# A change to a kernel

A Trainium2 kernel in Tile for eight cores. Each change is traced through the code before it is run; then its result is given, and at the end why.

## The inputs

From the reference program:

~~~python
kernel_name = 'mk_macaron_d2_jaxref_r8_523bbe'
~~~

The reference program's inputs, by name, type and shape, before any split over the cores:

~~~text
L0_attn_x: bfloat16 [2, 1024, 256]
L0_attn_w_qkv: bfloat16 [768, 256]
L0_attn_w_proj: bfloat16 [256, 256]
L0_ffn_w_fc: bfloat16 [640, 256]
L0_ffn_w_proj: bfloat16 [256, 640]
L1_attn_wq: bfloat16 [256, 256]
L1_attn_wk: bfloat16 [256, 64]
L1_attn_wv: bfloat16 [256, 64]
L1_attn_wo: bfloat16 [256, 256]
L1_ffn_w1: bfloat16 [1024, 256]
L1_ffn_b1: bfloat16 [1024]
L1_ffn_w2: bfloat16 [256, 1024]
L1_ffn_b2: bfloat16 [256]
~~~

## The kernel

This version passes the check below.

~~~python
import concourse.bass as bass
from concourse import mybir
F32 = mybir.dt.float32
BF = mybir.dt.bfloat16
I32 = mybir.dt.int32
ALU = mybir.AluOpType
ACT = mybir.ActivationFunctionType
AX = mybir.AxisListType
def input_shard_spec():
    return {}
def kernel(tc, ins, outs):
    nc = tc.nc
    out = outs[0]
    with (
        tc.sbuf_pool(name="const", bufs=1) as cpool,
        tc.sbuf_pool(name="work", bufs=2) as wpool,
        tc.psum_pool(name="psum", bufs=1) as pp,
    ):
        Kernel(tc, nc, ins, out, cpool, wpool, pp).run()
class Kernel:
    def __init__(self, tc, nc, ins, out, cpool, wpool, pp):
        self.tc, self.nc, self.ins, self.out = tc, nc, ins, out
        self.c, self.w, self.pp = cpool, wpool, pp
    def ct(self, shape, dt, name):
        return self.c.tile(shape, dt, name=name)
    def wt(self, shape, dt, name, bufs=2):
        return self.w.tile(shape, dt, name=name, tag=name, bufs=bufs)
    def big(self, shape, dt=F32):
        return self.pp.tile(shape, dt, name="big", tag="big", bufs=2)
    def st(self, shape, dt=F32):
        return self.pp.tile(shape, dt, name="st", tag="st", bufs=2)
    def pv(self, shape, dt=F32):
        return self.pp.tile(shape, dt, name="pv", tag="pv", bufs=1)
    def misc(self, shape, dt=F32):
        return self.pp.tile(shape, dt, name="misc", tag="misc", bufs=1)
    def run(self):
        self.loads()
        self.consts()
        self.prep_ffn0()
        self.prep_l0attn()
        xa = [self.ffn0(self.x1[t], f"xa{t}") for t in range(2)]
        self.prep_l0proj()
        yT = self.ct([128, 2, 16, 2, 8], BF, "yT")
        for t in range(2):
            self.attn0(t, xa[t], yT)
        xb = [self.ffn0(self.x2[t], f"xb{t}") for t in range(2)]
        self.prep_ffn1()
        self.prep_l1attn()
        x = []
        for t in range(2):
            x2 = self.l0_proj(t, yT, xb[t])
            x3 = self.ffn0(x2, f"x3_{t}")
            x4 = self.ffn1(x3, f"x4_{t}")
            x.append(x4)
            self.kv_stage(t, x4)
        for t in range(2):
            x5 = self.attn1(t, x[t])
            x6 = self.ffn1(x5, f"x6_{t}", BF)
            self.emit_out(t, x6)
    def loads(self):
        nc = self.nc
        ins = {k: (a[:, :, :] if len(a.shape) == 3 else a[:, :] if len(a.shape) == 2 else a[:]) for k, a in self.ins.items()}
        x = ins["L0_attn_x"]
        pid = nc.sync.partition_id()
        pida = nc.scalar.partition_id()
        b, cc = pida // 4, pida % 4
        xf = x.flatten_outer_dims()
        self.x1, self.x2 = [], []
        x1 = self.ct([128, 2, 256], BF, "x1")
        nc.sync.dma_start(out=x1[:], in_=xf[bass.ds(pid * 256, 256), :].rearrange("(t p) d -> p t d", p=128))
        self.wfc = self.ct([128, 5, 256], BF, "wfc")
        nc.scalar.dma_start(out=self.wfc[:], in_=ins["L0_ffn_w_fc"].rearrange("(n p) d -> p n d", p=128))
        self.wpr = self.ct([128, 2, 640], BF, "wpr")
        nc.sync.dma_start(out=self.wpr[:], in_=ins["L0_ffn_w_proj"].rearrange("(n p) d -> p n d", p=128))
        self.wqkv = self.ct([128, 6, 256], BF, "wqkv")
        nc.scalar.dma_start(out=self.wqkv[:], in_=ins["L0_attn_w_qkv"].rearrange("(n p) d -> p n d", p=128))
        xv = x.rearrange("b (i c t) d -> b c i t d", c=4, t=16)
        x2 = self.ct([128, 2, 256], BF, "x2")
        for t in range(2):
            src = xv[bass.ds(b, 1), bass.ds(cc, 1), t * 8 : (t + 1) * 8]
            for i in range(8):
                nc.scalar.dma_start(out=x2[16 * i : 16 * (i + 1), t, :], in_=src[0, 0, i])
        self.x1 = [x1[:, t, :] for t in range(2)]
        self.x2 = [x2[:, t, :] for t in range(2)]
        self.wp0 = self.ct([128, 2, 256], BF, "wp0")
        nc.sync.dma_start(out=self.wp0[:], in_=ins["L0_attn_w_proj"].rearrange("(n p) d -> p n d", p=128))
        self.w1 = self.ct([128, 8, 256], BF, "w1")
        nc.sync.dma_start(out=self.w1[:], in_=ins["L1_ffn_w1"].rearrange("(n p) d -> p n d", p=128))
        self.w2 = self.ct([128, 2, 1024], BF, "w2")
        nc.sync.dma_start(out=self.w2[:], in_=ins["L1_ffn_w2"].rearrange("(n p) d -> p n d", p=128))
        self.b1 = self.ct([1, 1024], BF, "b1")
        nc.sync.dma_start(out=self.b1[:], in_=ins["L1_ffn_b1"].unsqueeze(0))
        self.b2 = self.ct([1, 256], BF, "b2")
        nc.sync.dma_start(out=self.b2[:], in_=ins["L1_ffn_b2"].unsqueeze(0))
        self.wq = self.ct([128, 2, 256], BF, "wq")
        nc.sync.dma_start(out=self.wq[:], in_=ins["L1_attn_wq"].rearrange("(n p) d -> p n d", p=128))
        self.wk = self.ct([128, 2, 64], BF, "wk")
        nc.sync.dma_start(out=self.wk[:], in_=ins["L1_attn_wk"].rearrange("(n p) d -> p n d", p=128))
        self.wv = self.ct([128, 2, 64], BF, "wv")
        nc.sync.dma_start(out=self.wv[:], in_=ins["L1_attn_wv"].rearrange("(n p) d -> p n d", p=128))
        self.wo = self.ct([64, 4, 256], BF, "wo")
        wov = ins["L1_attn_wo"].rearrange("(j h d) e -> h j d e", h=4, d=8)
        for h in range(4):
            nc.sync.dma_start(out=self.wo[:, h, :], in_=wov[h])
    def consts(self):
        nc = self.nc
        v, g = nc.vector, nc.gpsimd
        io = lambda name, shape, pat, base=0, cm=0, dt=F32: self._iota(name, shape, pat, base, cm, dt)
        pi = io("pi", [128, 1], [[0, 1]], 0, 1, I32)
        def icol(name, s1, op0, s2=None, op1=None):
            a = self.ct([128, 1], I32, name + "_i")
            if op1 is None:
                v.tensor_scalar(out=a[:], in0=pi[:], scalar1=s1, scalar2=None, op0=op0)
            else:
                v.tensor_scalar(out=a[:], in0=pi[:], scalar1=s1, scalar2=s2, op0=op0, op1=op1)
            f = self.ct([128, 1], F32, name)
            v.tensor_copy(out=f[:], in_=a[:])
            return f
        pf = self.ct([128, 1], F32, "pf")
        v.tensor_copy(out=pf[:], in_=pi[:])
        p15 = icol("p15", 15, ALU.bitwise_and)
        p31 = icol("p31", 31, ALU.bitwise_and)
        p24 = icol("p24", 24, ALU.bitwise_and)
        pd16 = icol("pd16", 4, ALU.logical_shift_right)
        p16s = icol("p16s", 16, ALU.bitwise_and, 2, ALU.logical_shift_left)
        tq = self.ct([128, 1], F32, "tq")
        v.tensor_tensor(out=tq[:], in0=p15[:], in1=p16s[:], op=ALU.add)
        def eq(name, shape, pat, col, dt=BF, scale=None):
            r = io(name + "_r", shape, pat)
            o = self.ct(shape, dt, name)
            v.tensor_scalar(out=o[:], in0=r[:], scalar1=col[:, 0:1], scalar2=None, op0=ALU.is_equal)
            return o
        self.ident = eq("ident", [128, 128], [[1, 128]], pf)
        self.maskA = eq("maskA", [128, 256], [[1, 16], [0, 16]], p15)
        self.maskU = eq("maskU", [128, 128], [[1, 8], [0, 16]], pd16)
        self.onesblk = eq("onesblk", [128, 8], [[1, 8]], pd16)
        self.iq = eq("iq", [128, 128], [[0, 4], [1, 32]], p31)
        def colmask(name, val):
            o = self.ct([128, 1], F32, name)
            v.tensor_scalar(out=o[:], in0=p24[:], scalar1=float(val), scalar2=None, op0=ALU.is_equal)
            return o
        self.mlK, self.mlQ, self.onesK = colmask("mlK", 8), colmask("mlQ", 16), colmask("onesK", 24)
        wr = io("wr", [128, 224], [[16, 7], [64, 2], [1, 16]], -48)
        pidv = nc.vector.partition_id()
        cc = pidv % 4
        self.negm = self.ct([128, 128], BF, "negm")
        v.tensor_scalar(out=self.negm[:], in0=wr[:, bass.ds(96 - cc * 32, 128)], scalar1=tq[:, 0:1], scalar2=-1e30, op0=ALU.is_gt, op1=ALU.mult)
        self.slot = (pidv // 4) * 4
        self.onesf = self.ct([128, 128], F32, "onesf")
        g.memset(self.onesf[:], 1.0)
        self.ones1 = self.ct([1, 128], BF, "ones1")
        g.memset(self.ones1[:], 1.0)
        self.nhalf = self.ct([128, 1], F32, "nhalf")
        g.memset(self.nhalf[:], -0.5)
    def _iota(self, name, shape, pat, base, cm, dt):
        t = self.ct(shape, dt, name)
        kw = {} if dt == I32 else {"allow_small_or_imprecise_dtypes": True}
        self.nc.gpsimd.iota(t[:], pattern=pat, base=base, channel_multiplier=cm, **kw)
        return t
    def absmean(self, w, n, eps, name, on_act):
        nc = self.nc
        s = self.ct([128, 1], F32, name + "_s")
        flat = w[:].rearrange("p a b -> p (a b)")
        if on_act:
            junk = self.wt([128, 2048], BF, "junk", 1)
            nc.scalar.activation(out=junk[:, : n // 128], in_=flat, func=ACT.Abs, accum_out=s[:])
        else:
            nc.vector.tensor_reduce(out=s[:], in_=flat, axis=AX.X, op=ALU.add, apply_absolute_value=True)
        ps = self.misc([128, 1])
        nc.tensor.matmul(ps[:], lhsT=self.onesf[:], rhs=s[:], start=True, stop=True)
        am = self.ct([128, 1], F32, name + "_am")
        nc.vector.tensor_scalar(out=am[:], in0=ps[:], scalar1=1.0 / n, scalar2=eps, op0=ALU.mult, op1=ALU.max)
        return am
    def ternary(self, w, am, k, name):
        nc = self.nc
        shape = list(w.shape)
        thr = self.ct([128, 2], F32, name + "_thr")
        nc.vector.tensor_scalar(out=thr[:, 0:1], in0=am[:], scalar1=k, scalar2=None, op0=ALU.mult)
        nc.vector.tensor_scalar(out=thr[:, 1:2], in0=am[:], scalar1=-k, scalar2=None, op0=ALU.mult)
        a = self.wt([128, 2048], BF, "tern_a", 1)
        b = self.wt([128, 2048], BF, "tern_b", 1)
        n = shape[1] * shape[2]
        flat = w[:].rearrange("p a b -> p (a b)")
        nc.vector.tensor_scalar(out=a[:, :n], in0=flat, scalar1=thr[:, 0:1], scalar2=None, op0=ALU.is_gt)
        nc.vector.tensor_scalar(out=b[:, :n], in0=flat, scalar1=thr[:, 1:2], scalar2=None, op0=ALU.is_lt)
        nc.vector.tensor_tensor(out=flat, in0=a[:, :n], in1=b[:, :n], op=ALU.subtract)
    def transposed(self, w, name, copy=None):
        nc = self.nc
        A, B = w.shape[1], w.shape[2]
        o = self.ct([128, B // 128, A * 128], BF, name)
        ncol = A * 128
        for kt in range(B // 128):
            ps = self.big([128, A * 128], BF) if ncol > 1024 else self.st([128, A * 128], BF)
            for a in range(A):
                nc.tensor.transpose(ps[:, a * 128 : (a + 1) * 128], w[:, a, kt * 128 : (kt + 1) * 128], self.ident[:])
            (copy or nc.scalar.copy)(out=o[:, kt, :], in_=ps[:])
        return o
    def prep_ffn0(self):
        nc = self.nc
        am1 = self.absmean(self.wfc, 640 * 256, 1e-5, "fc", False)
        am2 = self.absmean(self.wpr, 640 * 256, 1e-5, "pr", True)
        self.ternary(self.wfc, am1, 0.7, "fc")
        self.wfcT = self.transposed(self.wfc, "wfcT")
        self.ternary(self.wpr, am2, 0.7, "pr")
        self.wprT = self.transposed(self.wpr, "wprT")
        self.c0 = self.ct([128, 1], F32, "c0")
        nc.vector.tensor_scalar(out=self.c0[:], in0=am1[:], scalar1=am1[:, 0:1], scalar2=0.5, op0=ALU.mult, op1=ALU.mult)
        nc.vector.tensor_scalar(out=self.c0[:], in0=self.c0[:], scalar1=am2[:, 0:1], scalar2=None, op0=ALU.mult)
    def prep_l0attn(self):
        self.wqkvT = self.transposed(self.wqkv, "wqkvT")
        self.wqrep = self.ct([128, 2, 16, 8, 16], BF, "wqrep")
        for kt in range(2):
            self.nc.gpsimd.tensor_copy(
                out=self.wqrep[:, kt],
                in_=self.wqkvT[:, kt, 0:256].rearrange("p (i d) -> p i d", d=16).unsqueeze(2).broadcast_to([128, 16, 8, 16]),
            )
    def prep_l0proj(self):
        self.wp0T = self.transposed(self.wp0, "wp0T")
    def prep_ffn1(self):
        am1 = self.absmean(self.w1, 1024 * 256, 1e-8, "w1", True)
        am2 = self.absmean(self.w2, 1024 * 256, 1e-8, "w2", True)
        self.ternary(self.w1, am1, 0.5, "w1")
        self.ternary(self.w2, am2, 0.5, "w2")
        self.w1T = self.transposed(self.w1, "w1T")
        self.w2T = self.transposed(self.w2, "w2T")
    def prep_l1attn(self):
        nc = self.nc
        g = nc.gpsimd
        self.wqA = self.ct([128, 2, 2, 4, 4, 32], BF, "wqA")
        self.wkA = self.ct([128, 2, 2, 4, 32], BF, "wkA")
        g.memset(self.wqA[:], 0.0)
        g.memset(self.wkA[:], 0.0)
        for kt in range(2):
            for grp in range(2):
                src = self.wq[:, kt, grp * 128 : (grp + 1) * 128].rearrange("p (j h d) -> p h j d", j=4, h=4)
                srk = self.wk[:, kt, grp * 32 : (grp + 1) * 32].rearrange("p (j d) -> p j d", j=4)
                for rep in range(3):
                    g.tensor_copy(out=self.wqA[:, kt, grp, :, :, rep * 8 : rep * 8 + 8], in_=src)
                    g.tensor_copy(out=self.wkA[:, kt, grp, :, rep * 8 : rep * 8 + 8], in_=srk)
        self.wvP = self.ct([128, 2, 8, 8], BF, "wvP")
        g.tensor_copy(out=self.wvP[:], in_=self.wv[:].rearrange("p k (j d) -> p k d j", d=8))
        self.KT = self.ct([128, 2, 8, 128], BF, "KT")
        self.V = self.ct([128, 8, 72], BF, "V")
        self.Qt = [self.ct([128, 2, 512], BF, f"Qt{t}") for t in range(2)]
        self.KV = [self.ct([128, 3, 128], BF, f"KV{t}") for t in range(2)]
        self.KVall = [self.ct([128, 8, 384], BF, f"KVall{t}") for t in range(2)]
        self.Mst = [self.ct([128, 4, 128], BF, f"Mst{i}") for i in range(4)]
        for m in self.Mst:
            g.memset(m[:], 0.0)
        for t in range(2):
            g.memset(self.KV[t][64:128, 2, :], 1.0)
    def ln_T(self, x):
        nc = self.nc
        st = self.wt([128, 6], F32, "bnst")
        nc.vector.bn_stats(out=st[:], in_=x)
        mv = self.wt([128, 2], F32, "bnmv")
        nc.vector.bn_aggr(out=mv[:], in_=st[:])
        rs = self.wt([128, 2], F32, "rs")
        nc.gpsimd.tensor_scalar(out=rs[:, 0:1], in0=mv[:, 1:2], scalar1=1e-5, scalar2=None, op0=ALU.add)
        nc.gpsimd.tensor_tensor(out=rs[:, 1:2], in0=rs[:, 0:1], in1=self.nhalf[:], op=ALU.pow)
        xn = self.wt([128, 256], BF, "xn")
        nc.vector.tensor_scalar(out=xn[:], in0=x, scalar1=mv[:, 0:1], scalar2=rs[:, 1:2], op0=ALU.subtract, op1=ALU.mult)
        ps = self.misc([128, 2, 128], BF)
        for kt in range(2):
            nc.tensor.transpose(ps[:, kt, :], xn[:, kt * 128 : (kt + 1) * 128], self.ident[:])
        xnT = self.wt([128, 2, 128], BF, "xnT")
        nc.vector.tensor_copy(out=xnT[:], in_=ps[:])
        return xnT
    def ffn0(self, x, name):
        nc = self.nc
        xnT = self.ln_T(x)
        h = self.big([128, 5, 128])
        for n in range(5):
            for kt in range(2):
                nc.tensor.matmul(h[:, n, :], lhsT=self.wfcT[:, kt, n * 128 : (n + 1) * 128], rhs=xnT[:, kt, :], start=kt == 0, stop=kt == 1)
        r = self.wt([128, 5, 128], BF, "ffr")
        nc.scalar.activation(out=r[:], in_=h[:], func=ACT.Relu)
        r2 = self.wt([128, 5, 128], BF, "ffr2")
        nc.vector.tensor_tensor(out=r2[:], in0=r[:], in1=r[:], op=ALU.mult)
        y = self.st([128, 256])
        for n in range(5):
            nc.tensor.matmul(y[:], lhsT=r2[:, n, :], rhs=self.wprT[:, n, :], start=n == 0, stop=n == 4)
        xo = self.ct([128, 256], F32, name)
        nc.vector.scalar_tensor_tensor(out=xo[:], in0=y[:], scalar=self.c0[:, 0:1], in1=x, op0=ALU.mult, op1=ALU.add)
        return xo[:]
    @property
    def wprT_(self):
        return self.wprT
    def ffn1(self, x, name, odt=F32):
        nc = self.nc
        xnT = self.ln_T(x)
        h = self.big([128, 8, 128])
        for n in range(8):
            for kt in range(2):
                nc.tensor.matmul(h[:, n, :], lhsT=self.w1T[:, kt, n * 128 : (n + 1) * 128], rhs=xnT[:, kt, :], start=kt == 0, stop=False)
            nc.tensor.matmul(h[:, n, :], lhsT=self.b1[:, n * 128 : (n + 1) * 128], rhs=self.ones1[:], start=False, stop=True)
        r = self.wt([128, 8, 128], BF, "f1r")
        nc.scalar.activation(out=r[:], in_=h[:], func=ACT.Gelu)
        y = self.st([128, 256])
        for n in range(8):
            nc.tensor.matmul(y[:], lhsT=r[:, n, :], rhs=self.w2T[:, n, :], start=n == 0, stop=False)
        nc.tensor.matmul(y[:], lhsT=self.ones1[:], rhs=self.b2[:], start=False, stop=True)
        xo = self.ct([128, 256], odt, name)
        nc.vector.scalar_tensor_tensor(out=xo[:], in0=y[:], scalar=0.5, in1=x, op0=ALU.mult, op1=ALU.add)
        return xo[:]
    def attn0(self, t, xa, yT):
        nc = self.nc
        xnT = self.ln_T(xa)
        W = self.wqkvT
        kps = self.st([128, 2, 128])
        for jt in range(2):
            for kt in range(2):
                nc.tensor.matmul(kps[:, jt, :], lhsT=W[:, kt, 256 + jt * 128 : 256 + (jt + 1) * 128], rhs=xnT[:, kt, :], start=kt == 0, stop=kt == 1)
        KTt = self.wt([128, 2, 128], BF, "a0k")
        nc.scalar.copy(out=KTt[:], in_=kps[:])
        vps = self.st([128, 256])
        for kt in range(2):
            nc.tensor.matmul(vps[:], lhsT=xnT[:, kt, :], rhs=W[:, kt, 512:768], start=kt == 0, stop=kt == 1)
        Vt = self.wt([128, 16, 16], BF, "a0v")
        nc.vector.tensor_copy(out=Vt[:].rearrange("p a b -> p (a b)"), in_=vps[:])
        Vx = self.wt([128, 16, 16, 16], BF, "a0vx")
        nc.gpsimd.tensor_tensor(
            out=Vx[:],
            in0=Vt[:].unsqueeze(2).broadcast_to([128, 16, 16, 16]),
            in1=self.maskA[:].rearrange("p (a d) -> p a d", a=16).unsqueeze(1).broadcast_to([128, 16, 16, 16]),
            op=ALU.mult,
        )
        Q = self.wt([128, 16, 128], BF, "a0q")
        for half in range(2):
            qps = self.big([128, 8, 128])
            for i8 in range(8):
                i = half * 8 + i8
                for kt in range(2):
                    lhs = self.wqrep[:, kt, i].rearrange("p j d -> p (j d)")
                    nc.tensor.matmul(qps[:, i8, :], lhsT=lhs, rhs=xnT[:, kt, :], start=kt == 0, stop=kt == 1)
            nc.scalar.copy(out=Q[:, half * 8 : (half + 1) * 8, :], in_=qps[:])
        sps = self.st([128, 16, 16])
        prods = []
        for half in range(2):
            for jt in range(2):
                pr = self.wt([128, 8, 128], BF, f"a0p{half}{jt}")
                nc.vector.tensor_tensor(
                    out=pr[:],
                    in0=Q[:, half * 8 : (half + 1) * 8, :],
                    in1=KTt[:, jt, :].unsqueeze(1).broadcast_to([128, 8, 128]),
                    op=ALU.mult,
                )
                for i8 in range(8):
                    nc.tensor.matmul(sps[:, half * 8 + i8, jt * 8 : (jt + 1) * 8], lhsT=pr[:, i8, :], rhs=self.onesblk[:], start=True, stop=True)
        m = self.wt([128, 16], F32, "a0m")
        nc.vector.tensor_reduce(out=m[:], in_=sps[:], axis=AX.X, op=ALU.max)
        s = self.wt([128, 16, 16], F32, "a0s")
        nc.vector.tensor_tensor(out=s[:], in0=sps[:], in1=m[:].unsqueeze(2).broadcast_to([128, 16, 16]), op=ALU.subtract)
        e = self.wt([128, 16, 16], F32, "a0e")
        nc.scalar.activation(out=e[:], in_=s[:], func=ACT.Exp, scale=0.25)
        l = self.wt([128, 16], F32, "a0l")
        nc.vector.tensor_reduce(out=l[:], in_=e[:], axis=AX.X, op=ALU.add)
        nc.vector.reciprocal(out=l[:], in_=l[:])
        P = self.wt([128, 16, 16], BF, "a0P")
        nc.vector.tensor_tensor(out=P[:].rearrange("p j i -> p i j"), in0=e[:], in1=l[:].unsqueeze(2).broadcast_to([128, 16, 16]), op=ALU.mult)
        R = self.wt([128, 16, 8, 16], BF, "a0R")
        nc.vector.tensor_tensor(
            out=R[:],
            in0=P[:].unsqueeze(2).broadcast_to([128, 16, 8, 16]),
            in1=self.maskU[:].rearrange("p (u i) -> p u i", u=8).unsqueeze(1).broadcast_to([128, 16, 8, 16]),
            op=ALU.mult,
        )
        ops = self.st([128, 2, 8, 16])
        for half in range(2):
            for j in range(16):
                nc.tensor.matmul(
                    ops[:, half].rearrange("p u i -> p (u i)"),
                    lhsT=Vx[:, j, half * 8 : (half + 1) * 8, :].rearrange("p a d -> p (a d)"),
                    rhs=R[:, j].rearrange("p u i -> p (u i)"),
                    start=j == 0,
                    stop=j == 15,
                )
        for half in range(2):
            nc.vector.tensor_copy(out=yT[:, half, :, t, :], in_=ops[:, half].rearrange("p u i -> p i u"))
    def l0_proj(self, t, yT, xb):
        nc = self.nc
        z = self.st([128, 256])
        for half in range(2):
            nc.tensor.matmul(
                z[:],
                lhsT=yT[:, half, t * 8 : (t + 1) * 8].rearrange("p i a b -> p (i a b)"),
                rhs=self.wp0T[:, half, :],
                start=half == 0,
                stop=half == 1,
            )
        xo = self.ct([128, 256], F32, f"xc{t}")
        nc.vector.tensor_tensor(out=xo[:], in0=z[:], in1=xb, op=ALU.add)
        return xo[:]
    def kv_stage(self, t, x):
        nc, tc = self.nc, self.tc
        xnT = self.ln_T(x)
        kps = self.st([128, 3, 128])
        for grp in range(2):
            for kt in range(2):
                nc.tensor.matmul(kps[:, grp, :], lhsT=self.wkA[:, kt, grp].rearrange("p j r -> p (j r)"), rhs=xnT[:, kt, :], start=kt == 0, stop=kt == 1)
        for kt in range(2):
            nc.tensor.matmul(kps[0:64, 2, :], lhsT=self.wvP[:, kt].rearrange("p d j -> p (d j)"), rhs=xnT[:, kt, :], start=kt == 0, stop=kt == 1)
        KV = self.KV[t]
        ak = self.wt([128, 2, 128], BF, "ak")
        nc.scalar.activation(out=ak[:], in_=kps[:, 0:2, :], func=ACT.Copy, scale=self.mlK[:, 0:1])
        nc.vector.scalar_tensor_tensor(out=KV[:, 0:2, :], in0=kps[:, 0:2, :], scalar=self.onesK[:, 0:1], in1=ak[:], op0=ALU.add, op1=ALU.subtract)
        nc.scalar.copy(out=KV[0:64, 2, :], in_=kps[0:64, 2, :])
        ev = self.KVall[t]
        mine = KV[:].rearrange("p a b -> p (a b)")
        with tc.collective(replica_groups=[list(range(8))], shared_outs=[ev[:]], sems=1) as cc:
            (recv,) = cc.sems
            inc = cc.remote_dma_broadcast_einops(ev[:], mine, remote_sem=recv, repeat="R p f -> S p R f")
            cc.wait_inc(recv, inc, acquire=[ev[:]])
        for grp in range(2):
            qps = self.st([128, 4, 128])
            for h in range(4):
                for kt in range(2):
                    nc.tensor.matmul(qps[:, h, :], lhsT=self.wqA[:, kt, grp, h].rearrange("p j r -> p (j r)"), rhs=xnT[:, kt, :], start=kt == 0, stop=kt == 1)
            aq = self.wt([128, 4, 128], BF, "aq")
            nc.scalar.activation(out=aq[:], in_=qps[:], func=ACT.Copy, scale=self.mlQ[:, 0:1])
            nc.vector.tensor_tensor(
                out=self.Qt[t][:, grp].rearrange("p (g h q) -> p h g q", g=4, h=4),
                in0=qps[:].rearrange("p h (g q) -> p h g q", g=4),
                in1=aq[:].rearrange("p h (g q) -> p h g q", g=4),
                op=ALU.subtract,
            )
        for s in range(2):
            nc.vector.tensor_copy(
                out=self.KT[:, s, t * 4 : (t + 1) * 4, :].rearrange("p g (c q) -> p g c q", c=4),
                in_=ev[:, bass.ds(self.slot, 4), s * 128 : (s + 1) * 128].rearrange("p c (g q) -> p g c q", g=4),
            )
        VT = self.wt([72, 4, 128], BF, "VT")
        nc.vector.tensor_copy(
            out=VT[:].rearrange("p g (c q) -> p g c q", c=4),
            in_=ev[0:72, bass.ds(self.slot, 4), 256:384].rearrange("p c (g q) -> p g c q", g=4),
        )
        vps = self.misc([128, 4, 72], BF)
        for g in range(4):
            nc.tensor.transpose(vps[:, g, :], VT[:, g, :], self.ident[0:72, 0:72])
        nc.vector.tensor_copy(out=self.V[:, t * 4 : (t + 1) * 4, :], in_=vps[:])
    def attn1(self, t, x):
        nc = self.nc
        g0 = 4 * t
        Y = self.wt([128, 4, 2, 32], BF, "Y", 1)
        for grp in range(2):
            KT, Qt = self.KT[:, grp], self.Qt[t][:, grp]
            Mst = self.Mst[2 * t + grp]
            if t == 0:
                for g in range(4):
                    n = 128 * (g + 1)
                    for jp in range(2):
                        S = self.big([128, 2, 512])
                        for jj in range(2):
                            r = slice(32 * (2 * jp + jj), 32 * (2 * jp + jj) + 32)
                            nc.tensor.matmul(S[:, jj, 0:n], lhsT=Qt[r, g * 128 : (g + 1) * 128], rhs=KT[r, 0 : g + 1, :].rearrange("p a b -> p (a b)"), start=True, stop=False)
                            nc.tensor.matmul(S[:, jj, n - 128 : n], lhsT=self.iq[r, :], rhs=self.negm[r, :], start=False, stop=True)
                        nc.vector.tensor_reduce(
                            out=Mst[:, g, :].rearrange("p (j r) -> p j r", r=32)[:, 2 * jp : 2 * jp + 2, 24:25],
                            in_=S[:, :, 0:n], axis=AX.X, op=ALU.max, negate=True,
                        )
            else:
                for g in range(4):
                    n2 = 128 * (g + 1)
                    for j in range(4):
                        S = self.big([128, 1024])
                        r = slice(32 * j, 32 * j + 32)
                        q = Qt[r, g * 128 : (g + 1) * 128]
                        nc.tensor.matmul(S[:, 0:512], lhsT=q, rhs=KT[r, 0:4, :].rearrange("p a b -> p (a b)"), start=True, stop=True)
                        nc.tensor.matmul(S[:, 512 : 512 + n2], lhsT=q, rhs=KT[r, 4 : 5 + g, :].rearrange("p a b -> p (a b)"), start=True, stop=False)
                        nc.tensor.matmul(S[:, 512 + n2 - 128 : 512 + n2], lhsT=self.iq[r, :], rhs=self.negm[r, :], start=False, stop=True)
                        nc.vector.tensor_reduce(out=Mst[:, g, 32 * j + 24 : 32 * j + 25], in_=S[:, 0 : 512 + n2], axis=AX.X, op=ALU.max, negate=True)
            mps = self.misc([128, 512])
            nc.tensor.matmul(mps[:], lhsT=self.ident[:], rhs=Qt, start=True, stop=False)
            for g in range(4):
                nc.tensor.matmul(mps[:, g * 128 : (g + 1) * 128], lhsT=Mst[:, g, :], rhs=self.ident[:], start=False, stop=g == 3)
            Qa = self.wt([128, 512], BF, "Qa")
            nc.scalar.copy(out=Qa[:], in_=mps[:])
            if t == 0:
                packs = [[0], [1, 3], [2]]
            else:
                packs = [[0], [1], [2], [3], [4], [5, 7], [6]]
            pv = self.pv([128, 4, 4, 9])
            first = True
            for pk in packs:
                for j in range(4):
                    r = slice(32 * j, 32 * j + 32)
                    S = self.st([128, 512])
                    off = 0
                    spans = []
                    for kb in pk:
                        gs = max(kb - g0, 0)
                        n = 128 * (4 - gs)
                        diag = kb >= g0
                        nc.tensor.matmul(S[:, off : off + n], lhsT=KT[r, kb, :], rhs=Qa[r, gs * 128 : 512], start=True, stop=not diag)
                        if diag:
                            nc.tensor.matmul(S[:, off : off + 128], lhsT=self.negm[r, :], rhs=self.iq[r, :], start=False, stop=True)
                        spans.append((kb, gs, off))
                        off += n
                    P = self.wt([128, 512], BF, "P", 4)
                    nc.scalar.activation(out=P[:, 0:off], in_=S[:, 0:off], func=ACT.Exp, scale=8.0 ** -0.5)
                    for kb, gs, o in spans:
                        for g in range(gs, 4):
                            c = o + (g - gs) * 128
                            nc.tensor.matmul(
                                pv[:, g, j, :], lhsT=P[:, c : c + 128], rhs=self.V[:, kb, :].rearrange("p (d j) -> p j d", j=8)[:, grp * 4 + j, :],
                                start=first, stop=kb == g0 + g, skip_group_check=True,
                            )
                            first = False
            rl = self.wt([128, 4, 4], F32, "rl")
            nc.vector.reciprocal(out=rl[:], in_=pv[:, :, :, 8])
            nc.vector.tensor_tensor(
                out=Y[:, :, grp, :].rearrange("p g (j d) -> p g j d", d=8),
                in0=pv[:, :, :, 0:8], in1=rl[:].unsqueeze(3).broadcast_to([128, 4, 4, 8]), op=ALU.mult,
            )
        yps = self.misc([64, 4, 128], BF)
        for g in range(4):
            nc.tensor.transpose(yps[:, g, :], Y[:, g].rearrange("p a b -> p (a b)"), self.ident[:])
        yt = self.wt([64, 4, 4, 32], BF, "yt")
        nc.vector.tensor_copy(out=yt[:].rearrange("p h g q -> p g h q"), in_=yps[:].rearrange("p g (h q) -> p g h q", h=4))
        z = self.misc([128, 256])
        for h in range(4):
            nc.tensor.matmul(z[:], lhsT=yt[:, h].rearrange("p g q -> p (g q)"), rhs=self.wo[:, h, :], start=h == 0, stop=h == 3)
        xo = self.ct([128, 256], F32, f"x5_{t}")
        nc.vector.tensor_tensor(out=xo[:], in0=z[:], in1=x, op=ALU.add)
        return xo[:]
    def emit_out(self, t, x):
        nc, tc = self.nc, self.tc
        ev = self.ct([128, 8, 256], BF, f"fin{t}")
        with tc.collective(replica_groups=[list(range(8))], shared_outs=[ev[:]], sems=1) as cc:
            (recv,) = cc.sems
            inc = cc.remote_dma_broadcast_einops(ev[:], x, remote_sem=recv, repeat="R p f -> S p R f")
            cc.wait_inc(recv, inc, acquire=[ev[:]])
        ov = self.out[:, :, :].rearrange("b (i c t) d -> b c i t d", c=4, t=16)
        engs = [nc.sync, nc.scalar]
        for r in range(8):
            dst = ov[r // 4, r % 4, t * 8 : (t + 1) * 8]
            engs[r % 2].dma_start(out=dst, in_=ev[:, r, :])
~~~

## The check

Each version is built for the chip and then run in the instruction-level simulator with its race detector on. The run must end, and the outputs must be finite and agree with the reference within bounds. A version can fail by a data race, a semaphore race, a deadlock, NaN or inf, wrong values, a read of memory that it has not written, or a refusal by the build. The simulator fills memory that was never written with NaN and refuses most reads of bytes that still belong to an earlier tile. Tile gives a tile its slot at its first write; tiles of one tag take their slots in the order in which the code first writes them, while other ready work may be reordered; a deadlock over slots is found when the kernel is built. The race detector takes semaphore waits and drains, with what follows from them, as order. Queue order serves between TensorE's matmuls and transposes, except in the row-tile case below; on another engine it does not order a compute instruction's write after an earlier compute instruction's read, whatever the distance. It also counts as data races, when nothing orders them, two engines on one PSUM bank and 32-partition quadrant, reads included; two matmuls from different row tiles of one tiling mode into one bank and quadrant; and two Pool instructions in which different Q7 cores both read or both write the same 16 partitions, the cores being counted from each operand's start partition. A wait on an engine's compute instruction covers its earlier compute instructions. Most reads of SBUF or PSUM bytes last written under another tensor's name are refused, padding included.

## Change 1, to the kernel above

~~~diff
--- before.py
+++ after.py
@@ -37,13 +37,13 @@
         self.loads()
         self.consts()
         self.prep_ffn0()
+        xa = [self.ffn0(self.x1[t], f"xa{t}") for t in range(2)]
         self.prep_l0attn()
-        xa = [self.ffn0(self.x1[t], f"xa{t}") for t in range(2)]
-        self.prep_l0proj()
         yT = self.ct([128, 2, 16, 2, 8], BF, "yT")
         for t in range(2):
             self.attn0(t, xa[t], yT)
         xb = [self.ffn0(self.x2[t], f"xb{t}") for t in range(2)]
+        self.prep_l0proj()
         self.prep_ffn1()
         self.prep_l1attn()
         x = []
@@ -61,47 +61,46 @@
         nc = self.nc
         ins = {k: (a[:, :, :] if len(a.shape) == 3 else a[:, :] if len(a.shape) == 2 else a[:]) for k, a in self.ins.items()}
         x = ins["L0_attn_x"]
-        pid = nc.sync.partition_id()
-        pida = nc.scalar.partition_id()
-        b, cc = pida // 4, pida % 4
+        def load(eng, name, key, shape, n=None):
+            t = self.ct(shape, BF, name)
+            src = ins[key] if n is None else ins[key].rearrange("(n p) d -> p n d", p=128)
+            eng.dma_start(out=t[:], in_=src)
+            return t
+        sy, sc, g = nc.sync, nc.scalar, nc.gpsimd
+        self.wfc = load(sy, "wfc", "L0_ffn_w_fc", [128, 5, 256], 5)
+        self.wpr = load(sc, "wpr", "L0_ffn_w_proj", [128, 2, 640], 2)
+        self.warm = self.ct([128, 1], F32, "warm")
+        nc.vector.memset(self.warm[:], 0.0)
+        nc.scalar.activation(out=self.warm[:], in_=self.warm[:], func=ACT.Exp)
+        pid = sy.partition_id()
+        b, cc = pid // 4, pid % 4
         xf = x.flatten_outer_dims()
-        self.x1, self.x2 = [], []
         x1 = self.ct([128, 2, 256], BF, "x1")
-        nc.sync.dma_start(out=x1[:], in_=xf[bass.ds(pid * 256, 256), :].rearrange("(t p) d -> p t d", p=128))
-        self.wfc = self.ct([128, 5, 256], BF, "wfc")
-        nc.scalar.dma_start(out=self.wfc[:], in_=ins["L0_ffn_w_fc"].rearrange("(n p) d -> p n d", p=128))
-        self.wpr = self.ct([128, 2, 640], BF, "wpr")
-        nc.sync.dma_start(out=self.wpr[:], in_=ins["L0_ffn_w_proj"].rearrange("(n p) d -> p n d", p=128))
-        self.wqkv = self.ct([128, 6, 256], BF, "wqkv")
-        nc.scalar.dma_start(out=self.wqkv[:], in_=ins["L0_attn_w_qkv"].rearrange("(n p) d -> p n d", p=128))
+        sy.dma_start(out=x1[:], in_=xf[bass.ds(pid * 256, 256), :].rearrange("(t p) d -> p t d", p=128))
+        self.wqkv = load(sy, "wqkv", "L0_attn_w_qkv", [128, 6, 256], 6)
         xv = x.rearrange("b (i c t) d -> b c i t d", c=4, t=16)
         x2 = self.ct([128, 2, 256], BF, "x2")
         for t in range(2):
             src = xv[bass.ds(b, 1), bass.ds(cc, 1), t * 8 : (t + 1) * 8]
-            for i in range(8):
-                nc.scalar.dma_start(out=x2[16 * i : 16 * (i + 1), t, :], in_=src[0, 0, i])
+            sy.dma_start(out=x2[:, t, :], in_=src[0, 0])
         self.x1 = [x1[:, t, :] for t in range(2)]
         self.x2 = [x2[:, t, :] for t in range(2)]
-        self.wp0 = self.ct([128, 2, 256], BF, "wp0")
-        nc.sync.dma_start(out=self.wp0[:], in_=ins["L0_attn_w_proj"].rearrange("(n p) d -> p n d", p=128))
-        self.w1 = self.ct([128, 8, 256], BF, "w1")
-        nc.sync.dma_start(out=self.w1[:], in_=ins["L1_ffn_w1"].rearrange("(n p) d -> p n d", p=128))
-        self.w2 = self.ct([128, 2, 1024], BF, "w2")
-        nc.sync.dma_start(out=self.w2[:], in_=ins["L1_ffn_w2"].rearrange("(n p) d -> p n d", p=128))
-        self.b1 = self.ct([1, 1024], BF, "b1")
-        nc.sync.dma_start(out=self.b1[:], in_=ins["L1_ffn_b1"].unsqueeze(0))
-        self.b2 = self.ct([1, 256], BF, "b2")
-        nc.sync.dma_start(out=self.b2[:], in_=ins["L1_ffn_b2"].unsqueeze(0))
-        self.wq = self.ct([128, 2, 256], BF, "wq")
-        nc.sync.dma_start(out=self.wq[:], in_=ins["L1_attn_wq"].rearrange("(n p) d -> p n d", p=128))
-        self.wk = self.ct([128, 2, 64], BF, "wk")
-        nc.sync.dma_start(out=self.wk[:], in_=ins["L1_attn_wk"].rearrange("(n p) d -> p n d", p=128))
-        self.wv = self.ct([128, 2, 64], BF, "wv")
-        nc.sync.dma_start(out=self.wv[:], in_=ins["L1_attn_wv"].rearrange("(n p) d -> p n d", p=128))
+        self.w1 = load(sy, "w1", "L1_ffn_w1", [128, 8, 256], 8)
+        self.w2 = load(sy, "w2", "L1_ffn_w2", [128, 2, 1024], 2)
+        self.wp0 = load(sy, "wp0", "L0_attn_w_proj", [128, 2, 256], 2)
+        self.b1 = self.ct([128, 1024], BF, "b1")
+        self.b2 = self.ct([128, 256], BF, "b2")
+        nc.vector.memset(self.b1[:], 0.0)
+        nc.vector.memset(self.b2[:], 0.0)
+        sy.dma_start(out=self.b1[0:1, :], in_=ins["L1_ffn_b1"].unsqueeze(0))
+        sy.dma_start(out=self.b2[0:1, :], in_=ins["L1_ffn_b2"].unsqueeze(0))
+        self.wq = load(sy, "wq", "L1_attn_wq", [128, 2, 256], 2)
+        self.wk = load(sy, "wk", "L1_attn_wk", [128, 2, 64], 2)
+        self.wv = load(sy, "wv", "L1_attn_wv", [128, 2, 64], 2)
         self.wo = self.ct([64, 4, 256], BF, "wo")
         wov = ins["L1_attn_wo"].rearrange("(j h d) e -> h j d e", h=4, d=8)
         for h in range(4):
-            nc.sync.dma_start(out=self.wo[:, h, :], in_=wov[h])
+            sy.dma_start(out=self.wo[:, h, :], in_=wov[h])
     def consts(self):
         nc = self.nc
         v, g = nc.vector, nc.gpsimd
@@ -131,8 +130,8 @@
             v.tensor_scalar(out=o[:], in0=r[:], scalar1=col[:, 0:1], scalar2=None, op0=ALU.is_equal)
             return o
         self.ident = eq("ident", [128, 128], [[1, 128]], pf)
-        self.maskA = eq("maskA", [128, 256], [[1, 16], [0, 16]], p15)
-        self.maskU = eq("maskU", [128, 128], [[1, 8], [0, 16]], pd16)
+        self.maskA = eq("maskA", [128, 16], [[1, 16]], p15, F32)
+        self.maskU = eq("maskU", [128, 8], [[1, 8]], pd16, F32)
         self.onesblk = eq("onesblk", [128, 8], [[1, 8]], pd16)
         self.iq = eq("iq", [128, 128], [[0, 4], [1, 32]], p31)
         def colmask(name, val):
@@ -148,7 +147,7 @@
         self.slot = (pidv // 4) * 4
         self.onesf = self.ct([128, 128], F32, "onesf")
         g.memset(self.onesf[:], 1.0)
-        self.ones1 = self.ct([1, 128], BF, "ones1")
+        self.ones1 = self.ct([128, 128], BF, "ones1")
         g.memset(self.ones1[:], 1.0)
         self.nhalf = self.ct([128, 1], F32, "nhalf")
         g.memset(self.nhalf[:], -0.5)
@@ -162,28 +161,39 @@
         s = self.ct([128, 1], F32, name + "_s")
         flat = w[:].rearrange("p a b -> p (a b)")
         if on_act:
-            junk = self.wt([128, 2048], BF, "junk", 1)
-            nc.scalar.activation(out=junk[:, : n // 128], in_=flat, func=ACT.Abs, accum_out=s[:])
+            junk = self.wt([128, 640], BF, "junk", 1)
+            tot = n // 128
+            nch = -(-tot // 640)
+            step = tot // nch
+            s = self.ct([128, nch], F32, name + "_sc")
+            for i in range(nch):
+                nc.scalar.activation(out=junk[:, :step], in_=flat[:, i * step : (i + 1) * step], func=ACT.Abs, accum_out=s[:, i : i + 1])
         else:
             nc.vector.tensor_reduce(out=s[:], in_=flat, axis=AX.X, op=ALU.add, apply_absolute_value=True)
         ps = self.misc([128, 1])
-        nc.tensor.matmul(ps[:], lhsT=self.onesf[:], rhs=s[:], start=True, stop=True)
+        nch = s.shape[1]
+        for i in range(nch):
+            nc.tensor.matmul(ps[:], lhsT=self.onesf[:], rhs=s[:, i : i + 1], start=i == 0, stop=i == nch - 1)
         am = self.ct([128, 1], F32, name + "_am")
         nc.vector.tensor_scalar(out=am[:], in0=ps[:], scalar1=1.0 / n, scalar2=eps, op0=ALU.mult, op1=ALU.max)
         return am
-    def ternary(self, w, am, k, name):
+    def ternary(self, w, am, k, name, on_pool=False):
         nc = self.nc
         shape = list(w.shape)
         thr = self.ct([128, 2], F32, name + "_thr")
         nc.vector.tensor_scalar(out=thr[:, 0:1], in0=am[:], scalar1=k, scalar2=None, op0=ALU.mult)
         nc.vector.tensor_scalar(out=thr[:, 1:2], in0=am[:], scalar1=-k, scalar2=None, op0=ALU.mult)
-        a = self.wt([128, 2048], BF, "tern_a", 1)
-        b = self.wt([128, 2048], BF, "tern_b", 1)
         n = shape[1] * shape[2]
         flat = w[:].rearrange("p a b -> p (a b)")
-        nc.vector.tensor_scalar(out=a[:, :n], in0=flat, scalar1=thr[:, 0:1], scalar2=None, op0=ALU.is_gt)
-        nc.vector.tensor_scalar(out=b[:, :n], in0=flat, scalar1=thr[:, 1:2], scalar2=None, op0=ALU.is_lt)
-        nc.vector.tensor_tensor(out=flat, in0=a[:, :n], in1=b[:, :n], op=ALU.subtract)
+        eng = self.nc.gpsimd if on_pool else self.nc.vector
+        step = 512 if on_pool else n
+        for i in range(0, n, step):
+            a = self.wt([128, step], BF, f"tern_a{step}", 1)
+            b = self.wt([128, step], BF, f"tern_b{step}", 1)
+            sl = flat[:, i : i + step]
+            eng.tensor_scalar(out=a[:], in0=sl, scalar1=thr[:, 0:1], scalar2=None, op0=ALU.is_gt)
+            eng.tensor_scalar(out=b[:], in0=sl, scalar1=thr[:, 1:2], scalar2=None, op0=ALU.is_lt)
+            eng.tensor_tensor(out=sl, in0=a[:], in1=b[:], op=ALU.subtract)
     def transposed(self, w, name, copy=None):
         nc = self.nc
         A, B = w.shape[1], w.shape[2]
@@ -210,7 +220,7 @@
         self.wqkvT = self.transposed(self.wqkv, "wqkvT")
         self.wqrep = self.ct([128, 2, 16, 8, 16], BF, "wqrep")
         for kt in range(2):
-            self.nc.gpsimd.tensor_copy(
+            self.nc.vector.tensor_copy(
                 out=self.wqrep[:, kt],
                 in_=self.wqkvT[:, kt, 0:256].rearrange("p (i d) -> p i d", d=16).unsqueeze(2).broadcast_to([128, 16, 8, 16]),
             )
@@ -219,8 +229,8 @@
     def prep_ffn1(self):
         am1 = self.absmean(self.w1, 1024 * 256, 1e-8, "w1", True)
         am2 = self.absmean(self.w2, 1024 * 256, 1e-8, "w2", True)
-        self.ternary(self.w1, am1, 0.5, "w1")
-        self.ternary(self.w2, am2, 0.5, "w2")
+        self.ternary(self.w1, am1, 0.5, "w1", True)
+        self.ternary(self.w2, am2, 0.5, "w2", True)
         self.w1T = self.transposed(self.w1, "w1T")
         self.w2T = self.transposed(self.w2, "w2T")
     def prep_l1attn(self):
@@ -249,26 +259,48 @@
             g.memset(m[:], 0.0)
         for t in range(2):
             g.memset(self.KV[t][64:128, 2, :], 1.0)
-    def ln_T(self, x):
+    def stats(self, x):
         nc = self.nc
         st = self.wt([128, 6], F32, "bnst")
         nc.vector.bn_stats(out=st[:], in_=x)
         mv = self.wt([128, 2], F32, "bnmv")
         nc.vector.bn_aggr(out=mv[:], in_=st[:])
-        rs = self.wt([128, 2], F32, "rs")
-        nc.gpsimd.tensor_scalar(out=rs[:, 0:1], in0=mv[:, 1:2], scalar1=1e-5, scalar2=None, op0=ALU.add)
-        nc.gpsimd.tensor_tensor(out=rs[:, 1:2], in0=rs[:, 0:1], in1=self.nhalf[:], op=ALU.pow)
-        xn = self.wt([128, 256], BF, "xn")
-        nc.vector.tensor_scalar(out=xn[:], in0=x, scalar1=mv[:, 0:1], scalar2=rs[:, 1:2], op0=ALU.subtract, op1=ALU.mult)
+        return mv
+    def rstd(self, mv, name="rs"):
+        nc = self.nc
+        rs = self.wt([128, 1], F32, name)
+        nc.gpsimd.scalar_tensor_tensor(out=rs[:], in0=mv[:, 1:2], scalar=1e-5, in1=self.nhalf[:], op0=ALU.add, op1=ALU.pow)
+        return rs
+    def tr2(self, xn):
+        nc = self.nc
         ps = self.misc([128, 2, 128], BF)
         for kt in range(2):
             nc.tensor.transpose(ps[:, kt, :], xn[:, kt * 128 : (kt + 1) * 128], self.ident[:])
         xnT = self.wt([128, 2, 128], BF, "xnT")
         nc.vector.tensor_copy(out=xnT[:], in_=ps[:])
         return xnT
+    def ln_T(self, x):
+        nc = self.nc
+        mv = self.stats(x)
+        rs = self.rstd(mv)
+        xn = self.wt([128, 256], BF, "xn")
+        nc.vector.tensor_scalar(out=xn[:], in0=x, scalar1=mv[:, 0:1], scalar2=rs[:, 0:1], op0=ALU.subtract, op1=ALU.mult)
+        return self.tr2(xn)
+    def center_T(self, x):
+        nc = self.nc
+        mv = self.stats(x)
+        xn = self.wt([128, 256], BF, "xn")
+        nc.vector.tensor_scalar(out=xn[:], in0=x, scalar1=mv[:, 0:1], scalar2=None, op0=ALU.subtract)
+        xnT = self.tr2(xn)
+        r2 = self.wt([128, 1], F32, "r2")
+        nc.vector.tensor_scalar(out=r2[:], in0=mv[:, 1:2], scalar1=1e-5, scalar2=None, op0=ALU.add)
+        nc.vector.reciprocal(out=r2[:], in_=r2[:])
+        return xnT, mv, r2
     def ffn0(self, x, name):
         nc = self.nc
-        xnT = self.ln_T(x)
+        xnT, mv, r2c = self.center_T(x)
+        sc = self.wt([128, 1], F32, "ffsc")
+        nc.vector.tensor_scalar(out=sc[:], in0=r2c[:], scalar1=self.c0[:, 0:1], scalar2=None, op0=ALU.mult)
         h = self.big([128, 5, 128])
         for n in range(5):
             for kt in range(2):
@@ -277,35 +309,37 @@
         nc.scalar.activation(out=r[:], in_=h[:], func=ACT.Relu)
         r2 = self.wt([128, 5, 128], BF, "ffr2")
         nc.vector.tensor_tensor(out=r2[:], in0=r[:], in1=r[:], op=ALU.mult)
-        y = self.st([128, 256])
+        y = self.pv([128, 256])
         for n in range(5):
             nc.tensor.matmul(y[:], lhsT=r2[:, n, :], rhs=self.wprT[:, n, :], start=n == 0, stop=n == 4)
         xo = self.ct([128, 256], F32, name)
-        nc.vector.scalar_tensor_tensor(out=xo[:], in0=y[:], scalar=self.c0[:, 0:1], in1=x, op0=ALU.mult, op1=ALU.add)
+        nc.vector.scalar_tensor_tensor(out=xo[:], in0=y[:], scalar=sc[:, 0:1], in1=x, op0=ALU.mult, op1=ALU.add)
         return xo[:]
-    @property
-    def wprT_(self):
-        return self.wprT
     def ffn1(self, x, name, odt=F32):
         nc = self.nc
         xnT = self.ln_T(x)
-        h = self.big([128, 8, 128])
+        r = self.wt([128, 8, 128], BF, "f1r")
+        for hf in range(2):
+            h = self.big([128, 4, 128])
+            for i in range(4):
+                n = hf * 4 + i
+                nc.tensor.matmul(h[:, i, :], lhsT=self.b1[:, n * 128 : (n + 1) * 128], rhs=self.ones1[:], start=True, stop=False)
+                for kt in range(2):
+                    nc.tensor.matmul(h[:, i, :], lhsT=self.w1T[:, kt, n * 128 : (n + 1) * 128], rhs=xnT[:, kt, :], start=False, stop=kt == 1)
+            nc.scalar.activation(out=r[:, hf * 4 : hf * 4 + 4, :], in_=h[:], func=ACT.Gelu)
+        y = self.pv([128, 256])
+        nc.tensor.matmul(y[:], lhsT=self.ones1[:], rhs=self.b2[:], start=True, stop=False)
         for n in range(8):
-            for kt in range(2):
-                nc.tensor.matmul(h[:, n, :], lhsT=self.w1T[:, kt, n * 128 : (n + 1) * 128], rhs=xnT[:, kt, :], start=kt == 0, stop=False)
-            nc.tensor.matmul(h[:, n, :], lhsT=self.b1[:, n * 128 : (n + 1) * 128], rhs=self.ones1[:], start=False, stop=True)
-        r = self.wt([128, 8, 128], BF, "f1r")
-        nc.scalar.activation(out=r[:], in_=h[:], func=ACT.Gelu)
-        y = self.st([128, 256])
-        for n in range(8):
-            nc.tensor.matmul(y[:], lhsT=r[:, n, :], rhs=self.w2T[:, n, :], start=n == 0, stop=False)
-        nc.tensor.matmul(y[:], lhsT=self.ones1[:], rhs=self.b2[:], start=False, stop=True)
+            nc.tensor.matmul(y[:], lhsT=r[:, n, :], rhs=self.w2T[:, n, :], start=False, stop=n == 7)
         xo = self.ct([128, 256], odt, name)
         nc.vector.scalar_tensor_tensor(out=xo[:], in0=y[:], scalar=0.5, in1=x, op0=ALU.mult, op1=ALU.add)
         return xo[:]
     def attn0(self, t, xa, yT):
         nc = self.nc
-        xnT = self.ln_T(xa)
+        xnT, mv, r2c = self.center_T(xa)
+        rs = self.rstd(mv, "rs0")
+        r2q = self.wt([128, 1], F32, "r2q")
+        nc.vector.tensor_scalar(out=r2q[:], in0=r2c[:], scalar1=0.25, scalar2=None, op0=ALU.mult)
         W = self.wqkvT
         kps = self.st([128, 2, 128])
         for jt in range(2):
@@ -317,14 +351,15 @@
         for kt in range(2):
             nc.tensor.matmul(vps[:], lhsT=xnT[:, kt, :], rhs=W[:, kt, 512:768], start=kt == 0, stop=kt == 1)
         Vt = self.wt([128, 16, 16], BF, "a0v")
-        nc.vector.tensor_copy(out=Vt[:].rearrange("p a b -> p (a b)"), in_=vps[:])
+        nc.scalar.copy(out=Vt[:].rearrange("p a b -> p (a b)"), in_=vps[:])
         Vx = self.wt([128, 16, 16, 16], BF, "a0vx")
-        nc.gpsimd.tensor_tensor(
-            out=Vx[:],
-            in0=Vt[:].unsqueeze(2).broadcast_to([128, 16, 16, 16]),
-            in1=self.maskA[:].rearrange("p (a d) -> p a d", a=16).unsqueeze(1).broadcast_to([128, 16, 16, 16]),
-            op=ALU.mult,
-        )
+        for a in range(16):
+            if a % 4 == 1:
+                nc.gpsimd.tensor_scalar(out=Vx[:, :, a, :], in0=Vt[:], scalar1=self.maskA[:, a : a + 1], scalar2=None, op0=ALU.mult)
+            elif a % 4 == 3:
+                nc.scalar.activation(out=Vx[:, :, a, :], in_=Vt[:], func=ACT.Copy, scale=self.maskA[:, a : a + 1])
+            else:
+                nc.vector.tensor_scalar(out=Vx[:, :, a, :], in0=Vt[:], scalar1=self.maskA[:, a : a + 1], scalar2=None, op0=ALU.mult)
         Q = self.wt([128, 16, 128], BF, "a0q")
         for half in range(2):
             qps = self.big([128, 8, 128])
@@ -352,19 +387,19 @@
         s = self.wt([128, 16, 16], F32, "a0s")
         nc.vector.tensor_tensor(out=s[:], in0=sps[:], in1=m[:].unsqueeze(2).broadcast_to([128, 16, 16]), op=ALU.subtract)
         e = self.wt([128, 16, 16], F32, "a0e")
-        nc.scalar.activation(out=e[:], in_=s[:], func=ACT.Exp, scale=0.25)
+        nc.scalar.activation(out=e[:], in_=s[:], func=ACT.Exp, scale=r2q[:, 0:1])
         l = self.wt([128, 16], F32, "a0l")
         nc.vector.tensor_reduce(out=l[:], in_=e[:], axis=AX.X, op=ALU.add)
         nc.vector.reciprocal(out=l[:], in_=l[:])
+        nc.vector.tensor_scalar(out=l[:], in0=l[:], scalar1=rs[:, 0:1], scalar2=None, op0=ALU.mult)
         P = self.wt([128, 16, 16], BF, "a0P")
         nc.vector.tensor_tensor(out=P[:].rearrange("p j i -> p i j"), in0=e[:], in1=l[:].unsqueeze(2).broadcast_to([128, 16, 16]), op=ALU.mult)
         R = self.wt([128, 16, 8, 16], BF, "a0R")
-        nc.vector.tensor_tensor(
-            out=R[:],
-            in0=P[:].unsqueeze(2).broadcast_to([128, 16, 8, 16]),
-            in1=self.maskU[:].rearrange("p (u i) -> p u i", u=8).unsqueeze(1).broadcast_to([128, 16, 8, 16]),
-            op=ALU.mult,
-        )
+        for u in range(8):
+            if u in (2, 5):
+                nc.scalar.activation(out=R[:, :, u, :], in_=P[:], func=ACT.Copy, scale=self.maskU[:, u : u + 1])
+            else:
+                nc.vector.tensor_scalar(out=R[:, :, u, :], in0=P[:], scalar1=self.maskU[:, u : u + 1], scalar2=None, op0=ALU.mult)
         ops = self.st([128, 2, 8, 16])
         for half in range(2):
             for j in range(16):
~~~

### Trace

1. The hunks, in order.
- `run`: `ffn0(self.x1[t])` now precedes `prep_l0attn`; `prep_l0proj` follows the `xb` list.
- `loads`: a `load` helper; `warm`; `x2` in one DMA per `t` on sync; `b1`, `b2` become 128 rows, zeroed, with row 0 loaded.
- `consts`: `maskA` is [128,16] F32, `maskU` [128,8] F32, `ones1` [128,128].
- `absmean`: ScalarE sums in chunks, into columns of `s`; `junk` is 640 wide.
- `ternary`: tags `tern_a{step}`, optionally on Pool in pieces of 512.
- `wqrep` is copied by VectorE.
- `ln_T` splits into `stats`, `rstd`, `tr2`; `center_T` is new, and so are the tags `r2`, `rs0`, `ffsc`, `r2q`.
- `ffn0` and `ffn1`: `y` moves from tag `st` to `pv`; `h` in `ffn1` becomes two halves, bias first.
- `attn0`: normalisation is deferred; `Vx` and `R` are built per column by several engines.

2. Do the moved calls read something not yet set? `ffn0` needs `wfcT`, `wprT`, `c0`, all set in `prep_ffn0`, and `ident` from `consts`. `wp0T` is first read in `l0_proj`, after `prep_l0proj`. `wqkvT` is first read in `attn0`, after `prep_l0attn`. Closed by the order in `run`.

3. `x2` DMA: `src` is [1,1,8,16,256], so `src[0, 0]` is [8,16,256] against `x2[:, t, :]`, [128,256]. Is the rank mismatch refused? `engs[r % 2].dma_start(out=dst, in_=ev[:, r, :])` pairs the same shapes the other way round, in code that builds. Element order puts row (i,t) on partition 16i+t, exactly the old `16 * i : 16 * (i + 1)` placement. The new offsets `b`, `cc` come from `sy.partition_id()` and are used on sync, their own engine. The SBUF destination steps one row per partition over 128 rows. What remains is a register offset on the DRAM side, which the old `x1` load on sync also has.

4. Bias as a K=128 product. `b1` is zero except row 0, `ones1` is all ones: the sum over 128 rows is `b1[0, n*128+m]`. Rows 1 to 127 are written by `nc.vector.memset(self.b1[:], 0.0)`, and row 0 overlaps between memset and DMA, a write-after-write that Tile tracks. `y` starts as the sum of `b2` rows, which is `b2`. No unwritten byte enters a matmul.

5. `ffn1` PSUM. `h` is [128,4,128] F32, 2048 bytes, one bank. For i=0 to 3 the bias matmul has `start=True`, which clears bits over the bank; the Trainium skill's PSUM page says only bits are cleared, not data. Group i-1 is complete before group i starts, so its sums stay. The two halves take consecutive `big` slots. ScalarE fills `r` columns 0-3, then 4-7, and n=0..7 are read afterwards. Same value as before.

6. Can `pv` with one buffer deadlock? `y` of `ffn0` is read by `scalar_tensor_tensor` before the next `pv` user. In `attn1`, each group's `pv` is read by `reciprocal` and the multiply before the next group's first matmul, and the following `ffn1` comes later. Every last access precedes the next first write in code order. PSUM total: big 2x2 banks, st 2, pv 1, misc 1, which is 8 banks.

7. `absmean`. `wpr`: 1280 columns, `nch` 2, `step` 640. `w1`, `w2`: 2048, `nch` = 4, `step` 512. All columns are covered and `junk` is wide enough. The VectorE path has `s.shape[1]` = 1. Matmuls accumulate with start at i=0, stop at the last. The first `s`, `name + "_s"`, is never written on the ScalarE path; a slot comes at first write, so it takes none and nobody reads it.

8. `ternary` on Pool: i = 0, 512, 1024, 1536. `a` and `b` have one buffer each; trip 2's write to `a` follows trip 1's subtract, a write after a read on the same engine, and Tile orders tile accesses. All operands start at partition 0, so core k stays on its own 16 partitions. The in-place write to `sl` follows the ScalarE Abs read through `am` and the tile history. VectorE path: n=1280 for both `wfc` and `wpr`, one tag.

9. `rstd`: `gpsimd.scalar_tensor_tensor` computes (var + 1e-5) pow -0.5, both inputs [128,1] in SBUF. Is it legal on Pool? The passing code ran both ALU ops there, in `tensor_scalar` and `tensor_tensor`; the Trainium skill does not say whether the fused form is accepted. This stays a residual risk of refusal, with nothing printed against it.

10. `ffn0` algebra: relu(rstd·z)² = rstd²·relu(z)². `r2` = 1/(var+eps), `sc` = `r2`·`c0`, applied per token in the final op, whose partition is the token. Correct. bf16 rounding is relative, so the missing scale costs no accuracy. `r2[:]` is reciprocated in place, as `l[:]` already is.

11. `attn0` algebra: scores are products of q and k of the same token, and partition p of `sps` is that token. The raw score carries 1/rstd², and `scale=r2q` is 0.25/(var+eps). The max is subtracted before a positive scale, so exponents remain at most 0. V lacks rstd; `l` is multiplied by `rs`, so `P` supplies it after the normaliser is formed. Correct.

12. `Vx`: for a=0 VectorE, 1 Pool, 2 VectorE, 3 ScalarE, up to 15 ScalarE: all 16 columns are written. `maskA[p,a]` is a == p&15, as before. Slices are 32-byte runs at disjoint addresses, so concurrent engines share no byte; the matmuls reading `Vx` depend on all writers. `R`: u=2 and 5 on ScalarE, six on VectorE, all 8 covered. The scales are F32 [128,1] slices, legal pointer scalars. Pool reads `Vt` in SBUF, not PSUM; `vps` is read by ScalarE only.

13. Space: `junk` falls from 4096 to 1280 bytes, ternary scratch from 8192 to 5120+2048, masks shrink; the new tiles are a few bytes each. `b1`, `b2`, `ones1` reserved those bytes on all partitions already. The sum falls.

14. Work tags: `bnmv`, `r2`, `xnT`, `rs0` have two slots, and each is consumed within its call. `rs0` lives to the end of `attn0`, used twice in all. No slot cycle.

15. Forecast: no fault is found. The riskiest new access is the three-engine fill of `Vx`, closed by the disjoint `Vx[:, :, a, :]` slices with all sixteen values of `a` covered; the residual doubts are the fused Pool instruction and the `x2` DMA shape, the latter closed by `emit_out`. The version is expected to pass.

Verdict before the run: it passes the check (chance of passing: 82 in 100).

### Result

The version was refused by the build.

~~~text
ValueError: I-391: Engine Pool is invalid for TensorScalarPtr instruction. Must be DVE. A scalar_tensor_tensor runs only on the Vector engine (DVE), and the compiler refuses the program. Use nc.vector.scalar_tensor_tensor
~~~

## Trying a fix

Step 9 left this open. The message's Pool TensorScalarPtr instruction is `nc.gpsimd.scalar_tensor_tensor` in `rstd`, the only such call outside VectorE. The repair restores the passing Pool pair, `tensor_scalar` add then `tensor_tensor` pow.

~~~diff
--- before.py
+++ after.py
@@ -269,6 +269,7 @@
     def rstd(self, mv, name="rs"):
         nc = self.nc
-        rs = self.wt([128, 1], F32, name)
-        nc.gpsimd.scalar_tensor_tensor(out=rs[:], in0=mv[:, 1:2], scalar=1e-5, in1=self.nhalf[:], op0=ALU.add, op1=ALU.pow)
+        rs = self.wt([128, 2], F32, name)
+        nc.gpsimd.tensor_scalar(out=rs[:, 1:2], in0=mv[:, 1:2], scalar1=1e-5, scalar2=None, op0=ALU.add)
+        nc.gpsimd.tensor_tensor(out=rs[:, 0:1], in0=rs[:, 1:2], in1=self.nhalf[:], op=ALU.pow)
         return rs
     def tr2(self, xn):
~~~

Both Pool instructions ran in the passing kernel with the same operands. The result now lies in column 0, which `ln_T` and `attn0` read, and the tile grows by only 4 bytes per partition. The refusal should go. What it may have hidden is a later fault: the Pool `tensor_scalar` with a [128,1] scalar in `ternary` and `Vx`, or the merged `x2` DMA. Nothing printed speaks against either. Chance of passing: 80 in 100.

The patched version passed the check.

The pass confirms that the fused Pool call was the fault and that no second one lay behind it in this check; the patched version was not run on a chip. The patch cures the fault for the check and gives up only the fusion. "with the same operands" is loose to the point of false: the sum now goes to column 1 and the power to column 0, the reverse of before. No other printed place needs mending.

## Why change 1 failed

The build decides legality by the whole instruction and its engine: `scalar_tensor_tensor` belongs to the Vector engine, whatever ALU ops it carries. The rule comes from the build's message. Before the change `ln_T` was protected because it did the add and the `pow` in two separate instructions, each in a form that Pool takes. Shapes, values and order play no part.

On a chip. The build refuses this version, so no program exists and nothing reaches a chip.

The trace in hindsight. Step 9 raised the right question and then set it aside. Its evidence, that "the passing code ran both ALU ops there, in `tensor_scalar` and `tensor_tensor`", shows the two ops legal on Pool, not the fused instruction. The printed code gave a hint short of proof: before the change `scalar_tensor_tensor` stands only on `nc.vector`. Step 15 then named the `Vx` fill as the riskiest access, though step 9 held the open question about an instruction and its engine.

Step 14 says that `rs0` "lives to the end of `attn0`, used twice in all". Each `attn0` call reads it once, in the multiply of `l`, so twice holds over the two calls. That multiply is its last read; `P`, `R` and `ops` come after. The slot count is unaffected. Step 2 says that `wqkvT` "is first read in `attn0`": `prep_l0attn` itself reads it first, to fill `wqrep`, in the lines after the call that sets it, so the order still holds. The patched version keeps the `Vx` fill of step 12 and the `x2` DMA of step 3 as they were, and passes.

To carry over. When a change fuses two instructions into `scalar_tensor_tensor`, check that the fused instruction itself is allowed on the chosen engine: Pool accepting each ALU op in `tensor_scalar` and `tensor_tensor` does not show it, and the build accepts `scalar_tensor_tensor` on the Vector engine only.
